# A change to a kernel

A Trainium2 kernel in raw Bass. Each change is traced through the code before it is run; then its result is given, and at the end why.

## The inputs

From the reference program:

~~~python
kernel_name = 'mk_flamingo_gated_d2_seqx_r4_af06a6'
~~~

The reference program's inputs, by name, type and shape:

~~~text
x: float32 [2, 1024, 256]
ctx_2048: float32 [2, 77, 512]
mask_BxS2_if0: int32 [2, 77]
g_xattn: float32 [2]
g_ffn: float32 [2]
L0_xattn_W_in: float32 [256, 256]
L0_xattn_b_in: float32 [256]
L0_xattn_g_res: float32 [256]
L0_xattn_g_init: float32 [512]
L0_ffn_Wr: float32 [256, 8]
L0_ffn_br: float32 [8]
L0_ffn_W1: float32 [8, 256, 1024]
L0_ffn_b1: float32 [8, 1024]
L0_ffn_W2: float32 [8, 1024, 256]
L0_ffn_b2: float32 [8, 256]
L1_xattn_w_qkv: float32 [768, 256]
L1_xattn_w_proj: float32 [256, 256]
L1_xattn_b_proj: float32 [256]
L1_ffn_gate_w: float32 [32, 256]
L1_ffn_w1: float32 [32, 256, 192]
L1_ffn_w3: float32 [32, 256, 192]
L1_ffn_w2: float32 [32, 192, 256]
L1_ffn_e_bias: float32 [32]
~~~

## The kernel

This version passes the check below. Parts that the changes do not touch are left out, as marked.

~~~python
from contextlib import ExitStack, contextmanager
import numpy as np
import concourse.bass as bass
from concourse import mybir
F32 = mybir.dt.float32
BF16 = mybir.dt.bfloat16
F16 = mybir.dt.float16
U32 = mybir.dt.uint32
I32 = mybir.dt.int32
ALU = mybir.AluOpType
ACT = mybir.ActivationFunctionType
AX = mybir.AxisListType
P = 128
B, S, D = 2, 1024, 256
DK = D // P
NTOK = B * S
NTILE = NTOK // P
TPB = S // P
CL, CD = 77, 512
HB = 512
# ... lines 21 to 27 stand in the diff
HEADS, HD = 16, D // 16
GH = 4
NGRP = B * HEADS // GH
KEYS = CL + S
MT = 1 + TPB
QB = (0, 0, 1, 1, 0, 2)
KB = (0, 1, 0, 1, 2, 0)
XCH = 4
CNTB, DEPB = 4, 3
QROWS = len(QB) * HD
AROWS = QROWS + 3
LN_EPS = 1e-5
RMS_EPS = 1e-5
PATCH_EPS = 1e-3
# ... lines 42 to 55 stand in the diff
    def __init__(self, eng, sem, carrier=None):
        self.eng, self.sem, self.base, self.k, self.it, self.per, self.carrier = eng, sem, 0, 0, None, 0, carrier
    def __call__(self, ins):
        self.k += 1
        ins.then_inc(self.sem, 1)
        at = self.base + self.k
        self.eng.wait_ge(self.sem, at if self.it is None else self.it * self.per + at)
        if self.carrier is not None:
            self.eng.sem_inc(self.carrier, 1)
    @contextmanager
    def turns(self, it, per, times):
        self.base, self.k, self.it, self.per = self.base + self.k, 0, it, per
        yield
        assert self.k == per, (self.k, per)
        self.base, self.k, self.it = self.base + per * times, 0, None
def tile_loop(eng, n, ring, body):
    for j in range(ring + 1):
        body(j, j % ring, j // ring, j == 0, False)
    turns = (n - 2 - ring) // ring
    with eng.Fori(1, 1 + turns) as t:
        for u in range(ring):
            body(t * ring + (1 + u), (1 + u) % ring, t + (1 + u) // ring, False, False)
    for j in range(1 + ring + turns * ring, n):
        body(j, j % ring, j // ring, False, j == n - 1)
def moments(ch, nc, stats, n, mean, var, ve, tmp, eps):
# ... lines 81 to 84 left out
    v.tensor_scalar(mean, tmp[0], 0.5, None, ALU.mult)
    ch(v.tensor_tensor(tmp[3], tmp[1], tmp[1], ALU.mult))
    ch(v.tensor_scalar(tmp[2], tmp[2], 1.0 / n, None, ALU.mult))
    ch(v.scalar_tensor_tensor(var, tmp[3], 0.25, tmp[2], ALU.mult, ALU.add))
    ch(v.tensor_scalar(ve, var, eps, None, ALU.add))
def make_env(nc, ctx, a, out):
    e = Memory()
    e.nc, e.a, e.out = nc, a, out
    def sb(name, shape, dt=F32):
        return ctx.enter_context(nc.sbuf_tensor(name, shape, dt))
    e.used = []
    def new_semaphore(name):
# ... lines 97 to 103 stand in the diff
    e.ident = sb("ident", [P, P])
    e.identb = sb("identb", [P, P], BF16)
    e.not_earlier = sb("not_earlier", [P, P], BF16)
    e.onesb = sb("onesb", [P, P], BF16)
    e.iota = sb("iota", [P, P])
    e.iota_p = sb("iota_p", [P, 1])
# ... lines 110 to 118 left out
    e.ebias = sb("ebias", [P, E1])
    e.expert = sb("expert", [1, P], I32)
    e.token_u = sb("token_u", [P, NT1 + RING1], U32)
# ... lines 122 to 124 left out
    e.xg = sb("xg", [P, RING1, D])
    e.ysb = sb("ysb", [P, RING1, D])
# ... lines 127 to 130 left out
    e.ps = ctx.enter_context(nc.psum_tensor("ps", [P, 8, HB], F32))
# ... lines 132 to 134 left out
    e.y = [dram("y0", [NTOK * K0 + P, D]), dram("y1", [NT1 * P, D])]
    e.qp = dram("q_parts", [3, D, NTOK], BF16)
    e.kp = dram("k_parts", [3, D, B, KEYS], BF16)
    def carve(off, shape, dt=F32, base=e.arena):
        n = int(np.prod(shape))
        words = n * (2 if dt in (BF16, F16) else 4) // 4
        v = base[:].rearrange("p a b -> p (a b)") if len(base.shape) == 3 else base[:]
        v = v[:, off // 4: off // 4 + words]
        if dt != F32:
            v = v.bitcast(dt)
        if len(shape) == 2:
            v = v.rearrange("p (a b) -> p a b", b=shape[1])
        if len(shape) == 3:
            v = v.rearrange("p (a b c) -> p a b c", b=shape[1], c=shape[2])
        if len(shape) == 4:
            v = v.rearrange("p (a b c d) -> p a b c d", b=shape[1], c=shape[2], d=shape[3])
        return v
# ... lines 152 to 159 stand in the diff
    e.wqkvT = carve(o, [DK, 3 * D]); o += DK * 3 * D * 4
    e.ctx = carve(o, [B, CD])[0:CL]; o += B * CD * 4
    e.b1T = carve(o, [E0 * HK0]); o += E0 * HK0 * 4
    e.wr = carve(o, [DK, E0]); o += DK * E0 * 4
    e.br = carve(o, [E0]); o += E0 * 4
    e.free0 = o
    e.dep = carve(o, [B, D]); o += B * D * 4
    e.plug = carve(o, [NTOK], BF16); o += NTOK * 2
    e.winT = carve(o, [DK, D]); o += DK * D * 4
    e.free1 = o
    o = TOP
    e.wprojT = carve(o, [DK, D]); o += DK * D * 4
    e.bproj = carve(o, [D]); o += D * 4
    e.gateT = carve(o, [DK, E1])
    return e
def prepare(e):
    nc, a, ps = e.nc, e.a, e.ps
    sem = e.sem
# ... lines 178 to 197 left out
    earlier = buf([CL])[0:CL]
# ... lines 199 to 213 left out
    turn = []
# ... lines 215 to 217 left out
    MIXER_TURNS = len(turn)
# ... lines 219 to 231 left out
    with nc.Block() as block:
        @block.sync
        def _(sp):
            def load(dst, src, loaded):
                sp.dma_start(dst, src, allow_slow_non_contiguous=True).then_inc(loaded, 16)
# ... lines 237 to 262 left out
            sp.dma_start(e.b2bc, a["L0_ffn_b2"].rearrange("e d -> (e d)").partition_broadcast(P).rearrange("p (e d) -> p e d", d=D)).then_inc(e.w0_in, 16)
            for ex in range(E0):
                sp.dma_start(e.w2[:, ex], a["L0_ffn_W2"][ex].rearrange("(k p) d -> p k d", p=P)).then_inc(e.w0_in, 16)
        @block.gpsimd
        def _(pool):
# ... lines 268 to 278 left out
            g.affine_select(out=e.ident[:], in_=e.ident[:], compare_op=ALU.not_equal, fill=1.0, base=0, pattern=[[-1, P]], channel_multiplier=1).then_inc(ident_set, 1)
# ... lines 280 to 291 left out
        def _(pe):
            def turns(first, end):
                for n in range(first, end):
                    src, rows = turn[n][0:2]
# ... lines 296 to 317 left out
        def _(act):
            def copies(first, end):
                for n in range(first, end):
                    rows, dst, scale = turn[n][1:]
# ... lines 322 to 330 left out
            at = MIXER_TURNS
# ... lines 332 to 391 left out
def depool_mixer(e):
    nc, ps, sem = e.nc, e.ps, e.sem
# ... lines 394 to 399 left out
    xT = e.carve(U * D * 4, [U, DK, P], base=e.scr)
    oh = e.carve(2 * U * D * 4, [U, P], base=e.scr)
    with nc.Block() as block:
# ... lines 403 to 444 left out
        def _(act):
            for i in range(NTILE + 2):
                if i < NTILE:
                    if i >= U:
                        act.wait_ge(xT_raw, i - U + 1)
                    nc.scalar.activation(xn[:, i % U, :], e.x[:, i, :], ACT.Identity, scale=e.rstd[:, i:i + 1], bias=e.shift[:, i:i + 1]).then_inc(xn_ready, 1)
                if i >= 2:
                    j = i - 2
                    act.wait_ge(xT_raw, j + 1)
                    if j >= U:
                        act.wait_ge(mixed_raw, j - U + 1)
                    nc.scalar.activation(xT[:, j % U, :, :].rearrange("p k t -> p (k t)"), ps[:, j % U, 0:D], ACT.Copy).then_inc(xT_ready, 1)
def router(e, layer):
    nc, ps, sem = e.nc, e.ps, e.sem
# ... lines 459 to 464 left out
    U, R = 4, 8
    stored = [sem(nm + f"xn_stored{r}") for r in range(R)]
    xn = e.carve(0, [R, D], base=e.scr)
    xT = e.carve(R * D * 4, [U, DK, P], base=e.scr)
    e.logits = e.carve(LOGITS_AT, [NTILE, ne], base=e.scr)
    with nc.Block() as block:
        @block.vector
        def _(dve):
            v = nc.vector
            ch = Chain(dve, step)
            moments(ch, nc, e.stats, D, e.mean[:], e.var[:], e.ve[:], [e.tmp[:, n, :] for n in range(4)], LN_EPS)
            v.engine_nop().then_inc(var_ready, 1)
            dve.wait_ge(std_ready, 1)
            ch(v.reciprocal(e.rstd[:], e.std[:]))
            v.scalar_tensor_tensor(e.shift[:], e.mean[:], -1.0, e.rstd[:], ALU.mult, ALU.mult).then_inc(rstd_ready, 1)
            for i in range(NTILE):
                dve.wait_ge(lg_raw, i + 1)
                if layer == 0:
                    v.tensor_tensor(e.logits[:, i, :], ps[:, U + i % U, 0:ne], e.br, ALU.add).then_inc(lg_done, 1)
                else:
                    v.tensor_copy(e.logits[:, i, :], ps[:, U + i % U, 0:ne]).then_inc(lg_done, 1)
        @block.scalar
        def _(act):
            def norm(i):
                if i >= R:
                    act.wait_ge(stored[i % R], 16)
                    act.wait_ge(xT_raw, i - R + 1)
                nc.scalar.activation(xn[:, i % R, :], e.x[:, i, :], ACT.Identity, scale=e.rstd[:, i:i + 1], bias=e.shift[:, i:i + 1]).then_inc(xn_ready, 1)
            act.wait_ge(var_ready, 1)
            nc.scalar.activation(e.std[:], e.ve[:], ACT.Sqrt).then_inc(std_ready, 1)
            act.wait_ge(rstd_ready, 1)
            for i in range(NTILE + 2):
                if i < NTILE:
                    norm(i)
                if i >= 2:
                    act.wait_ge(xT_raw, i - 1)
                    if i - 2 >= U:
                        act.wait_ge(lg_raw, i - 1 - U)
                    nc.scalar.activation(xT[:, (i - 2) % U, :, :].rearrange("p k t -> p (k t)"), ps[:, (i - 2) % U, 0:D], ACT.Copy).then_inc(xT_ready, 1)
        @block.sync
        def _(sp):
            for i in range(NTILE):
                sp.wait_ge(xn_ready, i + 1)
                sp.dma_start(e.xn[layer][i * P:(i + 1) * P, :], xn[:, i % R, :]).then_inc(stored[i % R], 16)
            for r in range(R):
                sp.wait_ge(stored[r], 16 * (NTILE // R))
# ... lines 511 to 528 left out
def route(e, layer):
    nc, ps, sem = e.nc, e.ps, e.sem
    ne, kk, nt = ((E0, K0, NT0), (E1, K1, NT1))[layer]
    nm = f"ro{layer}_"
    step, act_in, act_out, pool_step = (sem(nm + n) for n in ("step", "act_in", "act_out", "pool_step"))
# ... lines 534 to 553 left out
    sel, sig = (e.logits, None) if layer == 0 else (place, e.logits)
# ... lines 555 to 558 left out
    first = buf([1])
# ... lines 560 to 563 left out
    choice_rows = NTOK if layer == 0 else 0
    spare = buf([1])
    w = buf([NTILE, kk]); tot = buf([NTILE])
    row_i = buf([nt]).bitcast(I32); none = buf([nt]) if layer == 0 else None
    if layer == 0:
        row_is, col_is, off = ([buf([W, n]) for _ in range(2)] for n in (P, nt, P))
    else:
        row_is = [flat(place).bitcast(F16)[:, n * W * P:(n + 1) * W * P].rearrange("p (w c) -> p w c", c=P) for n in range(2)]
        col_is = [flat(upto_i).bitcast(F16)[:, n * W * nt:(n + 1) * W * nt].rearrange("p (w c) -> p w c", c=nt) for n in range(2)]
        off = [flat(work)[:, n * 2 * P:(n + 1) * 2 * P].rearrange("p (w c) -> p w c", c=P) for n in range(2)]
    def rows_before(t):
        return t // 2 * sum(WA) + t % 2 * WA[0]
# ... lines 576 to 586 stand in the diff
            g_.iota(row1, pattern=[[P, NTILE], [choice_rows, kk]], base=1, channel_multiplier=1, allow_small_or_imprecise_dtypes=True)
            g_.iota(minus_row1, pattern=[[-P, NTILE], [-choice_rows, kk]], base=-1, channel_multiplier=-1, allow_small_or_imprecise_dtypes=True)
            g_.iota(spare, pattern=[[0, 1]], base=NTOK * kk + 1, channel_multiplier=1, allow_small_or_imprecise_dtypes=True).then_inc(pool_step, 1)
        @block.scalar
        def _(act):
            act.wait_ge(act_in, 1)
            if layer == 0:
# ... lines 594 to 613 left out
        def _(dve):
            v = nc.vector
            ch = Chain(dve, step)
            if layer == 1:
                v.engine_nop().then_inc(act_in, 1)
# ... lines 619 to 628 left out
            if layer == 0:
                ch(v.tensor_tensor(w, top[:, :, 0:kk], bc(top[:, :, 0], kk), ALU.subtract))
                v.engine_nop().then_inc(act_in, 1)
# ... lines 632 to 670 left out
            for t in range(TURNS):
# ... lines 672 to 675 left out
                for u in range(WA[t % 2], W):
                    v.tensor_scalar(row_is[t % 2][:, u, :], e.iota[:], pf[:, q + u:q + u + 1], rf[:, q + u:q + u + 1], ALU.is_equal, ALU.mult).then_inc(col_ready, 1)
# ... lines 678 to 691 left out
        def _(pe):
# ... lines 693 to 696 left out
            for t in range(TURNS):
                for u in range(W):
# ... lines 699 to 705 left out
                    ins = nc.tensor.matmul(ps[:, 3, 0:nt], row_is[t % 2][:, u, :], col_is[t % 2][:, u, :], start=t == 0 and u == 0, stop=end)
                    ins.then_inc(token_raw if end else pick_used, 1)
            pe.wait_ge(first_ready, 1)
            nc.tensor.transpose(ps[0:1, 2, 0:P], first, e.ident[:]).then_inc(first_raw, 1)
def move_tiles(e, layer, block, gathered, tcol_ready, y_ready=None, y_stored=None):
    nt, ring = ((NT0, RING0), (NT1, RING1))[layer]
    carrier = e.sem(f"ga{layer}_carrier")
    LAG = 2 + ring
    @block.gpsimd
    def _(pool):
        def gather(j, r):
            pool.wait_ge(tcol_ready, j + 1)
            pool.sem_inc(carrier, 1)
            pool.indirect_dma_start(out=e.xg[:, r, :], out_offset=None, in_=e.xn[layer],
                                    in_offset=bass.IndirectOffsetOnAxis(ap=e.tcol[:, r:r + 1], axis=0)).then_inc(gathered[r], 16)
        def scatter(j, r):
# ... lines 722 to 725 left out
            if not (isinstance(j, int) and j == 0):
                pool.wait_ge(y_stored, j * 16)
                pool.sem_inc(carrier, 1)
            pool.indirect_dma_start(out=e.y[layer], out_offset=bass.IndirectOffsetOnAxis(ap=e.rcol[:, r:r + 1], axis=0),
                                    in_=e.ysb[:, r, :], in_offset=None).then_inc(y_stored, 16)
# ... lines 731 to 734 left out
        turns = (nt - head) // ring
# ... lines 736 to 743 left out
        if layer == 0:
            pool.wait_ge(y_stored, 16 * nt)
def token_column(e, dve, j, r, ready):
    e.nc.vector.tensor_copy(e.tcol[:, r:r + 1], e.token_u[:, bass.ds(j, 1)]).then_inc(ready, 1)
def experts0(e):
    nc, ps, sem = e.nc, e.ps, e.sem
# ... lines 750 to 752 left out
    y_raw, y_ready, tcol_ready = sem("e0_y_raw"), sem("e0_y_ready"), sem("e0_tcol_ready")
    y_stored = sem("e0_y_stored")
    w1_in = [sem(f"e0_w1_in{n}") for n in range(2)]
    xT = e.carve(0, [2, DK, P], base=e.scr)
    hT = e.carve(2 * DK * P * 4, [2, HK0, P], base=e.scr)
    w1 = e.w1
    HALF = HK0 // 2
    XB, HB0, YB = 0, 1, 5
    def at_least(j, n):
        return not isinstance(j, int) or j >= n
    def chunk(r, k):
        return ps[:, HB0 + r % 2 * 2 + k // HALF, (k % HALF) * P:(k % HALF + 1) * P]
    with nc.Block() as block:
        move_tiles(e, 0, block, gathered, tcol_ready, y_ready, y_stored)
        @block.sync
        def _(sp):
            def body(j, r, turn, first, last):
                ex = sp.value_load(e.expert[0:1, bass.ds(j, 1)], min_val=0, max_val=E0 - 1)
                if at_least(j, 2):
                    sp.wait_ge(h_raw, j * 2 - 2)
                sp.dma_start(w1[:, r % 2], e.a["L0_ffn_W1"][bass.ds(ex, 1)].rearrange("e (k p) h -> p (e k) h", p=P)).then_inc(w1_in[r % 2], 16)
            tile_loop(sp, NT0, RING0, body)
        @block.tensor
        def _(pe):
            pe.wait_ge(e.w0_in, 16 * (E0 + 1))
            def expert(j):
                return pe.value_load(e.expert[0:1, bass.ds(j, 1)], min_val=0, max_val=E0 - 1)
# ... lines 780 to 784 left out
            def up(j, r, turn):
                pe.wait_ge(w1_in[r % 2], turn * (RING0 // 2 * 16) + (r // 2 + 1) * 16)
                pe.wait_ge(xT_ready, j + 1)
                for n in range(HK0):
                    for k in range(DK):
                        ins = nc.tensor.matmul(chunk(r, n), w1[:, r % 2, k, n * P:(n + 1) * P], xT[:, r % 2, k, :], start=(k == 0), stop=(k == DK - 1))
                    if n % HALF == HALF - 1:
                        ins.then_inc(h_raw, 1)
            def down(j, r):
                ex = expert(j)
                if at_least(j, 2):
                    pe.wait_ge(y_ready, j - 1)
# ... lines 797 to 802 left out
                last.then_inc(y_raw, 1)
            def body(j, r, turn, first, last):
                up(j, r, turn)
                if not last:
                    turn_x(j + 1, (r + 1) % RING0, turn + (r + 1) // RING0)
                if not first:
                    down(j - 1, (r - 1) % RING0)
# ... lines 810 to 813 left out
        def _(act):
            def copy_x(j, r):
                act.wait_ge(x_turned, j + 1)
                nc.scalar.activation(xT[:, r % 2].rearrange("p k t -> p (k t)"), ps[:, XB, 0:D], ACT.Copy).then_inc(xT_ready, 1)
            def body(j, r, turn, first, last):
                if not last:
                    copy_x(j + 1, (r + 1) % RING0)
                ex = act.value_load(e.expert[0:1, bass.ds(j, 1)], min_val=0, max_val=E0 - 1)
                act.wait_ge(h_raw, j * 2 + 1)
                if at_least(j, 2):
                    act.wait_ge(y_raw, j - 1)
                for k in range(HALF):
                    nc.scalar.activation(hT[:, r % 2, k, :], chunk(r, k), ACT.Relu, bias=e.b1T[:, bass.ds(ex * HK0 + k, 1)]).then_inc(low_ready, 1)
            copy_x(0, 0)
            tile_loop(act, NT0, RING0, body)
        @block.vector
        def _(dve):
            v = nc.vector
            def out(j, r, turn, fresh):
                ex = dve.value_load(e.expert[0:1, bass.ds(j, 1)], min_val=0, max_val=E0 - 1)
                if not fresh:
                    dve.wait_ge(y_stored, j * 16 - (RING0 - 1) * 16)
                v.tensor_copy(e.rcol[:, r:r + 1], e.row_u[:, bass.ds(j, 1)])
                dve.wait_ge(y_raw, j + 1)
                v.tensor_tensor(e.ysb[:, r, :], ps[:, YB + r % 2, 0:D], e.b2bc[:, ex, :], ALU.add).then_inc(y_ready, 1)
# ... lines 839 to 842 left out
            def body(j, r, turn, first, last):
                ex = dve.value_load(e.expert[0:1, bass.ds(j, 1)], min_val=0, max_val=E0 - 1)
                dve.wait_ge(h_raw, j * 2 + 2)
                if at_least(j, 2):
                    dve.wait_ge(y_raw, j - 1)
                for k in range(HALF, HK0):
                    v.tensor_scalar(hT[:, r % 2, k, :], chunk(r, k), e.b1T[:, bass.ds(ex * HK0 + k, 1)], 0.0, ALU.add, ALU.max).then_inc(high_ready, 1)
                if not last:
                    next_column(j + 1, (r + 1) % RING0)
                if not first:
                    out(j - 1, (r - 1) % RING0, turn if r else turn - 1, isinstance(j, int) and j <= RING0)
            for j in range(RING0):
                token_column(e, dve, j, j, tcol_ready)
            next_column(0, 0)
            tile_loop(dve, NT0, RING0, body)
            out(NT0 - 1, (NT0 - 1) % RING0, (NT0 - 1) // RING0, False)
# ... lines 859 to 881 stand in the diff
                pe.wait_ge(gathered[r], turn * 16 + 16)
# ... lines 883 to 949 stand in the diff
            def out(j, r, turn):
                if at_least(j, RING1):
                    dve.wait_ge(y_stored[r], turn * 16)
                dve.wait_ge(y_raw, j + 1)
                v.tensor_copy(e.ysb[:, r, :], ps[:, YB + r % 2, 0:D]).then_inc(y_ready, 1)
            def next_column(j, r):
                if not isinstance(j, int) or j + RING1 < NT1:
# ... lines 957 to 966 stand in the diff
                    next_column(j + 1, (r + 1) % RING1)
            for j in range(RING1):
                token_column(e, dve, j, j, tcol_ready)
            next_column(0, 0)
# ... lines 971 to 984 stand in the diff
    nm = f"co{layer}_"
    U = 4
    got = [sem(nm + f"got{u}") for u in range(U)]
    step, added, stored = sem(nm + "step"), sem(nm + "added"), sem(nm + "stored")
    yg = e.carve(0, [U, kk, D], base=(e.scr, e.arena)[layer])
    TURNS = NTILE // U
    loads = 16 if layer == 0 else 16 * kk
    last_layer = layer == 1
    with nc.Block() as block:
        if layer == 0:
            @block.sync
            def _(sp):
                y = e.y[0][0:NTOK * kk, :].rearrange("(k i p) d -> p i k d", k=kk, p=P)
                def load(t):
                    for u in range(U):
                        i = t * U + u
                        if not isinstance(t, int):
                            sp.wait_ge(added, i - (U - 1))
                        sp.dma_start(yg[:, u, :, :], y[:, i, :, :]).then_inc(got[u], 16)
                load(0)
                with sp.Fori(1, TURNS) as t:
                    load(t)
        else:
            @block.gpsimd
            def _(pool):
                for i in range(NTILE):
                    u = i % U
                    if i >= U:
                        pool.wait_ge(added, i - (U - 1))
                    for k in range(kk):
                        pool.indirect_dma_start(out=yg[:, u, k, :], out_offset=None, in_=e.y[1],
                                                in_offset=bass.IndirectOffsetOnAxis(ap=e.slot_u[:, i, k:k + 1], axis=0)).then_inc(got[u], 16)
        @block.vector
        def _(dve):
            v = nc.vector
            if last_layer:
# ... lines 1021 to 1025 left out
                for k in range(kk):
                    ins = v.tensor_tensor(scores[:, k].rearrange("p (i e) -> p i e", e=E1), e.chosen[:, k], e.sig, ALU.mult)
                ch(ins)
                for k in range(kk):
                    ins = v.tensor_reduce(w[:, :, k], scores[:, k].rearrange("p (i e) -> p i e", e=E1), AX.X, ALU.add)
# ... lines 1031 to 1034 left out
            with dve.Fori(0, TURNS) as t:
                for pair in range(0, U, 2):
                    for k in range(kk):
                        for u in (pair, pair + 1):
# ... lines 1039 to 1043 left out
                            v.scalar_tensor_tensor(e.x[:, i, :], yg[:, u, k, :], e.gate[:, i, k:k + 1], e.x[:, i, :],
                                                   ALU.mult, ALU.add).then_inc(step if k < kk - 1 else added, 1)
# ... lines 1046 to 1052 left out
            def _(act):
                o = e.out.rearrange("b (t p) d -> p (b t) d", p=P)
                with act.Fori(0, NTILE) as i:
                    act.wait_ge(added, i + 1)
                    act.dma_start(o[:, i, :], e.x[:, i, :]).then_inc(stored, 16)
                act.wait_ge(stored, 16 * NTILE)
def attention_buffers(e):
    def place(start, end):
        at = [start]
# ... lines 1062 to 1087 left out
    e.att = e.carve(0, [NTILE, D], base=e.scr)
def project_qkv(e):
    nc, ps, sem, a = e.nc, e.ps, e.sem, e.a
# ... lines 1091 to 1094 left out
    e.loaded = [sem(f"at_loaded{u}") for u in range(2)]
# ... lines 1096 to 1099 left out
    CH = NTOK // HB
    kp = e.kp.rearrange("c (k p) b t -> k p b c t", p=P)
    SCALE = (float(HD) ** -0.5, 1.0)
    XB, VB, UB = 0, 2, 4
    with nc.Block() as block:
        @block.gpsimd
# ... lines 1106 to 1113 stand in the diff
                sp.wait_ge(unit_done, n + 1)
                sp.dma_start(kp[n % DK, :, n // DK, :, 0:CL], e.parts[1][:, n, :, 0:CL]).then_inc(stored[1][n], 16)
            for c in range(CH - 1):
                store_chunk(e, sp, c)
                if c * HB == S:
                    for n in range(4):
                        sp.wait_ge(stored[(c - 1) % 2][n], 16 * ((c + 1) // 2 + 1))
                    load_group(e, sp, 0, 0)
        @block.tensor
        def _(pe):
            for n in range(4):
                nc.tensor.transpose(ps[:, UB + n, 0:CL], e.ctx[:, n // DK, (n % DK) * P:(n % DK + 1) * P], e.ident[0:CL, 0:CL]).then_inc(unit_raw, 1)
            def turn(c):
                for u in range(U):
# ... lines 1128 to 1131 left out
                    for k in range(DK):
                        last = nc.tensor.transpose(ps[:, XB + i % 2, k * P:(k + 1) * P], e.xn_a[:, u, k * P:(k + 1) * P], e.ident[:])
# ... lines 1134 to 1154 left out
        def _(act):
# ... lines 1156 to 1163 left out
            def copy(c):
                for u in range(U):
                    i = c * U + u
                    act.wait_ge(xT_raw, i + 1)
                    nc.scalar.activation(e.xT_a[:, c % 2, :, u * P:(u + 1) * P], ps[:, XB + i % 2, 0:D].rearrange("p (k t) -> p k t", k=DK), ACT.Copy).then_inc(xT_ready, 1)
            def first_parts(c, w):
                for n in range(4):
# ... lines 1171 to 1174 left out
                    nc.scalar.activation(e.parts[c % 2][:, n, 0, 0:w], ps[:, UB + n, 0:w], ACT.Copy, scale=SCALE[n // DK] if c >= 0 else 1.0).then_inc(part0, 1)
            def second_parts(c, w):
                for n in range(4):
                    act.wait_ge(left1, (c + 1) * 4 + n + 1)
                    nc.scalar.activation(e.parts[c % 2][:, n, 1, 0:w], e.left[:, n, 0:w], ACT.Copy).then_inc(part1, 1)
# ... lines 1180 to 1194 left out
        def _(dve):
# ... lines 1196 to 1201 left out
            v.scalar_tensor_tensor(e.shift[:], e.mean[:], -1.0, e.rstd[:], ALU.mult, ALU.mult).then_inc(shift_ready, 1)
            for b in range(B):
                v.tensor_copy(e.v_all[0:CL, b, 0, :], e.ctx[:, b, D:2 * D])
            def left(c, w):
                for n in range(4):
# ... lines 1207 to 1209 left out
                    v.scalar_tensor_tensor(e.left[:, n, 0:w], ps[:, UB + n, 0:w], SCALE[n // DK] if c >= 0 else 1.0, e.parts[c % 2][:, n, 0, 0:w],
                                           ALU.mult, ALU.subtract).then_inc(left1, 1)
# ... lines 1212 to 1238 left out
def load_group(e, sp, g, u):
    qv = e.qp.rearrange("c (g h r) t -> c g r h t", h=GH, r=HD)
    kv = e.kp.rearrange("c (g h r) b t -> c g r h b t", h=GH, r=HD)
    b, gg = batch_of(g)
    for n, (cq, ck) in enumerate(zip(QB, KB)):
        rows = slice(n * HD, (n + 1) * HD)
        sp.dma_start(e.q_aug[u][rows, 0, :, :], qv[cq, gg, :, :, bass.ds(b * S, HB)]).then_inc(e.loaded[u], 16)
        sp.dma_start(e.k_aug[u][rows, :, 0:KEYS], kv[ck, gg, :, :, b, :]).then_inc(e.loaded[u], 16)
# ... lines 1247 to 1256 stand in the diff
LATE, NEXT, AHEAD = 0, 1, 2
HALF_AT, PREV_AT = MT + 1, 1
INVERT = 3
SPREAD = (2, 3, 4, 4, 3, 4, 3, 4, 4, 3, 3, 4, 4, 3, 4, 4, 4, 4)
SPLIT_AT = {LATE: 5, NEXT: 14}
# ... lines 1262 to 1264 left out
def attend(e):
    nc, ps, sem = e.nc, e.ps, e.sem
    loaded, q2_loaded = e.loaded, e.q2_loaded
# ... lines 1268 to 1274 left out
    MAXB, NMAXB, SB, NSB, AB, MB = 0, 3, 3, 3, 6, 7
# ... lines 1276 to 1315 left out
    class Odds:
        def __init__(self):
            self.base, self.n = 0, 0
        def at(self, base):
# ... lines 1320 to 1323 left out
    def projections_stored(eng):
        for n in range(2):
            for unit in range(4):
                eng.wait_ge(e.qkv_stored[n][unit], 16 * (NTOK // HB // 2 + n))
    with nc.Block() as block:
        @block.sync
        def _(sp):
# ... lines 1331 to 1338 left out
            def body(g, u, first, last):
                if not last:
                    if not first:
                        sp.wait_ge(s_raw, g * (GH * STEPS))
                    load_group(e, sp, g + 1, 1 - u)
                maxima(g, u, 1)
                if not last:
                    maxima(g + 1, 1 - u, 0)
            groups(sp, body)
        @block.gpsimd
        def _(pool):
# ... lines 1350 to 1370 left out
            def normalise(b, gg, c, count):
                pool.wait_ge(half_inverted, count)
                pool.sem_inc(carrier, 1)
                for t in range(HT):
                    ins = g_.tensor_tensor(e.att[:, b * TPB + (c * HT + t), bass.ds(gg * (GH * HD), GH * HD)].rearrange("p (h r) -> p h r", h=GH),
# ... lines 1376 to 1378 left out
                ins.then_inc(half_done, 1)
# ... lines 1380 to 1385 left out
            def body(g, u, first, last):
                if not last:
                    if not first:
                        pool.wait_ge(pv_done, g * STEPS)
                        pool.sem_inc(carrier, 1)
                    values(g + 1, 1 - u)
                if not first:
                    normalise(*batch_of(g - 1), 1, g * 2)
                negate(g, 1)
                normalise(*batch_of(g), 0, g * 2 + 1)
                if not last:
                    negate(g + 1, 0)
# ... lines 1398 to 1405 left out
        def _(pe):
# ... lines 1407 to 1420 left out
            def context_max(u, c, t):
                odd()
                for h in range(GH):
                    ins = nc.tensor.matmul(ps[:, MB, h * CL:(h + 1) * CL], e.q_aug[u][0:QROWS, c, h, t * P:(t + 1) * P],
# ... lines 1425 to 1430 left out
            def turn_half(count):
                pe.wait_ge(half_out, count)
                odd()
                for t in range(HT):
                    ins = nc.tensor.transpose(ps[:, MB, t * P:(t + 1) * P], e.oT[:, t * P:(t + 1) * P], e.ident[:])
                ins.then_inc(misc_raw, 1)
            def weigh(g, u, s):
                mt = s % MT
                k0, rows = key_rows(mt)
# ... lines 1440 to 1442 left out
                for h in range(GH):
                    ins = nc.tensor.matmul(ps[h * 32:h * 32 + HD + 1, AB, :], e.v_g[u][0:rows, mt, h, :], e.prob[s % 2][0:rows, h, :],
                                           start=(mt == 0), stop=(mt == MT - 1))
                ins.then_inc(pv_done, 1)
            def score(g, u, s, h):
                c, mt = divmod(s, MT)
                k0, rows = key_rows(mt)
# ... lines 1450 to 1465 left out
            def body(g, u, first, last):
# ... lines 1467 to 1469 left out
                for s in range(STEPS):
# ... lines 1471 to 1474 left out
                    def maxima(slot):
                        at = slot - skip
# ... lines 1477 to 1511 left out
        def _(act):
            odds = Odds()
            def out(count):
                act.wait_ge(pv_done, count * MT)
                nc.scalar.activation(e.oT, ps[:, AB, :], ACT.Copy).then_inc(half_out, 1)
            def turned(count):
# ... lines 1518 to 1521 left out
                nc.scalar.activation(e.sums, o[:, :, :, 0:HD + 1], ACT.Copy).then_inc(misc_done, 1)
            def body(g, u, first, last):
                odds.at(misc_before(g))
                for s in range(STEPS):
                    rows = key_rows(s % MT)[1]
                    for h in range(GH):
# ... lines 1528 to 1530 left out
                        nc.scalar.activation(e.prob[s % 2][0:rows, h, :], ps[0:rows, SB + (s * GH + h) % NSB, :], ACT.Exp).then_inc(p_ready, 1)
# ... lines 1532 to 1547 left out
        def _(dve):
# ... lines 1549 to 1559 left out
            def row_max(g, c):
                dve.wait_ge(max_done, g * (2 * MAXES) + (c + 1) * MAXES)
                dve.wait_ge(misc_done, odds.base + odds.n)
# ... lines 1563 to 1576 left out
            def body(g, u, first, last):
                odds.at(misc_before(g))
                before = maxima_before(g)
                for s in range(STEPS):
# ... lines 1581 to 1595 left out
                    for what, which, n in order:
# ... lines 1597 to 1599 left out
                        if what == "ctx":
# ... lines 1601 to 1603 left out
            odds.at(0)
# ... lines 1605 to 1613 left out
            groups(dve, body)
            invert(NGRP * 2, odds.next())
def next_of(g, u):
    return (g + 1 - (1 - u)) // 2
def project_out(e):
    nc, ps, sem, a = e.nc, e.ps, e.sem, e.a
    aT_raw, aT_ready, o_raw, biased, x_new = (sem("pj_" + n) for n in ("aT_raw", "aT_ready", "o_raw", "biased", "x_new"))
    U = 4
# ... lines 1622 to 1633 stand in the diff
                if i < NTILE:
                    if i >= U:
                        pe.wait_ge(aT_ready, i - U + 1)
                    for k in range(DK):
                        last = nc.tensor.transpose(ps[:, i % U, k * P:(k + 1) * P], e.att[:, i, k * P:(k + 1) * P], e.ident[:])
                    last.then_inc(aT_raw, 1)
                if i >= 2:
                    j = i - 2
                    pe.wait_ge(aT_ready, j + 1)
                    if j >= U:
                        pe.wait_ge(biased, j - U + 1)
                    for k in range(DK):
                        last = nc.tensor.matmul(ps[:, U + j % U, 0:D], aT[:, j % U, k, :], e.wprojT[:, k, :], start=(k == 0), stop=(k == DK - 1))
                    last.then_inc(o_raw, 1)
        @block.scalar
        def _(act):
            for i in range(NTILE):
                act.wait_ge(aT_raw, i + 1)
                if i >= U:
                    act.wait_ge(o_raw, i - U + 1)
                nc.scalar.activation(aT[:, i % U, :, :].rearrange("p k t -> p (k t)"), ps[:, i % U, 0:D], ACT.Copy).then_inc(aT_ready, 1)
        @block.vector
        def _(dve):
            v = nc.vector
            for i in range(NTILE + 2):
                if i < NTILE:
                    dve.wait_ge(o_raw, i + 1)
                    v.tensor_tensor(sums[:, i, :], ps[:, U + i % U, 0:D], e.bproj, ALU.add).then_inc(biased, 1)
                if 0 < i <= NTILE:
                    dve.wait_ge(biased, i)
                    v.scalar_tensor_tensor(e.x[:, i - 1, :], sums[:, i - 1, :], e.tg[:, 1:2], e.x[:, i - 1, :], ALU.mult, ALU.add).then_inc(x_new, 1)
                if i >= 2:
                    dve.wait_ge(x_new, i - 1)
                    v.bn_stats(e.stats[:, i - 2, :], e.x[:, i - 2, :])
# ... lines 1668 to 1690 left out
~~~

## The check

Each version is built for the chip and then run in the instruction-level simulator with its race detector on. The run must end, and the outputs must be finite and agree with the reference within bounds. A version can fail by a data race, a semaphore race, a deadlock, NaN or inf, wrong values, a read of memory that it has not written, or a refusal by the build. The simulator fills memory that was never written with NaN and refuses most reads of bytes that still belong to an earlier tile. The race detector takes semaphore waits and drains, with what follows from them, as order. Queue order serves between TensorE's matmuls and transposes, except in the row-tile case below; on another engine it does not order a compute instruction's write after an earlier compute instruction's read, whatever the distance. It also counts as data races, when nothing orders them, two engines on one PSUM bank and 32-partition quadrant, reads included; two matmuls from different row tiles of one tiling mode into one bank and quadrant; and two Pool instructions in which different Q7 cores both read or both write the same 16 partitions, the cores being counted from each operand's start partition. A wait on an engine's compute instruction covers its earlier compute instructions. Most reads of SBUF or PSUM bytes last written under another tensor's name are refused, padding included.

## Change 1, to the kernel above

~~~diff
--- before.py
+++ after.py
@@ -21,7 +21,6 @@
 E0, K0, H0 = 8, 2, 1024
 HK0 = H0 // P
 E1, K1, I1 = 32, 4, 192
-IH = I1 // 2
 NT0 = (NTOK * K0 - E0) // P + E0
 NT1 = (NTOK * K1 - E1) // P + E1
 RING0, RING1 = 4, 4
@@ -42,14 +41,15 @@
 W1_0, W2_0 = 0, E0 * DK * H0 * 4
 ARENA0_END = W2_0 + E0 * HK0 * D * 4
 W13_BYTES = DK * 2 * I1 * 4
-W2_1 = E1 * W13_BYTES
-ARENA = W2_1 + E1 * 2 * D * 4
+W2_1 = 0
+W13_1 = W2_1 + E1 * 2 * D * 4
+W2_TURN = 4
+ARENA = 163840
 E1_SCRATCH = 2 * 4 * D * 4
 LOGITS_AT = 3 * 4 * D * 4
 TOP = ARENA - (DK * D + D + DK * E1) * 4
-W2_TOP = (TOP - W2_1) // (2 * D * 4)
-EARLY = 26
-ATT0 = EARLY * W13_BYTES
+ATT0 = W13_1 + RING1 * W13_BYTES
+IA, IB = P, I1 - P
 class Memory:
     pass
 class Chain:
@@ -97,7 +97,7 @@
         e.used.append(nc.alloc_semaphore(name=name))
         return e.used[-1]
     e.sem = new_semaphore
-    e.w0_in, e.w13_early, e.w13_in, e.w2_in = (ctx.enter_context(nc.semaphore(n)) for n in ("w0_in", "w13_early", "w13_in", "w2_in"))
+    e.w0_in, e.w2_in = (ctx.enter_context(nc.semaphore(n)) for n in ("w0_in", "w2_in"))
     e.x = sb("x_resident", [P, NTILE, D])
     e.arena = sb("arena", [P, ARENA // 4])
     e.scr = sb("scratch", [P, NTILE * D])
@@ -152,8 +152,8 @@
     e.carve = carve
     e.w1 = carve(W1_0, [2, DK, H0])
     e.w2 = carve(W2_0, [E0, HK0, D])
-    e.w13 = carve(0, [E1, DK, 2 * I1])
     e.w2b = carve(W2_1, [E1, 2, D])
+    e.w13 = carve(W13_1, [RING1, DK, 2 * I1])
     o = e.b2_at = ARENA0_END
     e.b2bc = carve(o, [E0, D]); o += E0 * D * 4
     e.wqkv_at = o
@@ -576,11 +576,6 @@
     def bc(ap, n):
         return ap.unsqueeze(2).broadcast_to([P, ap.shape[1], n])
     with nc.Block() as block:
-        if layer == 1:
-            @block.sync
-            def _(sp):
-                for x in range(W2_TOP, E1):
-                    load_w2(e, sp, x)
         @block.gpsimd
         def _(pool):
             g_ = nc.gpsimd
@@ -859,23 +854,53 @@
 def experts1(e):
     nc, ps, sem = e.nc, e.ps, e.sem
     gathered = [sem(f"e1_gathered{r}") for r in range(RING1)]
+    w13_in = [sem(f"e1_w13_in{r}") for r in range(RING1)]
     x_turned, xT_ready = sem("e1_x_turned"), sem("e1_xT_ready")
-    gu_raw, silu_ready, a_ready, a_turned, aT_ready = (sem("e1_" + n) for n in ("gu_raw", "silu_ready", "a_ready", "a_turned", "aT_ready"))
+    gu_raw, silu_ready, h_ready = sem("e1_gu_raw"), sem("e1_silu_ready"), sem("e1_h_ready")
     y_raw, y_ready, tcol_ready = sem("e1_y_raw"), sem("e1_y_ready"), sem("e1_tcol_ready")
     y_stored = [sem(f"e1_y_stored{r}") for r in range(RING1)]
     o = 0
     xT = e.carve(o, [2, DK, P], base=e.scr); o += 2 * DK * P * 4
-    silu = e.carve(o, [2, I1], base=e.scr); o += 2 * I1 * 4
-    act_in = e.carve(o, [2, I1], base=e.scr); o += 2 * I1 * 4
-    aT = e.carve(o, [2, 2, P], base=e.scr); o += 2 * 2 * P * 4
+    silu = e.carve(o, [2, 2, P], base=e.scr); o += 2 * 2 * P * 4
+    hT = e.carve(o, [2, 2, P], base=e.scr); o += 2 * 2 * P * 4
     assert o <= E1_SCRATCH
-    XB, GB, TB, YB = 0, 2, 4, 6
+    XB, GB, UB, YB = 0, 2, 4, 6
+    LAG_Y = RING1 + 2
+    def chunk(r, n):
+        return ps[:, GB + r % 2, 0:P] if n == 0 else ps[:, UB + r % 2, (n - 1) * P:n * P]
     def at_least(j, n):
         return not isinstance(j, int) or j >= n
     def before(j, n):
         return not isinstance(j, int) or j < n
     with nc.Block() as block:
         move_tiles(e, 1, block, gathered, tcol_ready)
+        @block.sync
+        def _(sp):
+            def load(j, r):
+                ex = sp.value_load(e.expert[0:1, bass.ds(j, 1)], min_val=0, max_val=E1 - 1)
+                if at_least(j, RING1):
+                    sp.wait_ge(gu_raw, (j - RING1) * 2 + 2)
+                for at, name in ((0, "L1_ffn_w1"), (I1, "L1_ffn_w3")):
+                    sp.dma_start(e.w13[:, r, :, at:at + I1], e.a[name][bass.ds(ex, 1)].rearrange("e (k p) i -> p (e k) i", p=P)).then_inc(w13_in[r], 16)
+            def store(j, r):
+                sp.wait_ge(y_ready, j + 1)
+                sp.dma_start(e.y[1][bass.ds(j * P, P), :], e.ysb[:, r, :]).then_inc(y_stored[r], 16)
+            def body(j, r, turn, first, last):
+                load(j, r)
+                if at_least(j, LAG_Y):
+                    store(j - LAG_Y, (r - LAG_Y) % RING1)
+            for j in range(LAG_Y):
+                load(j, j % RING1)
+            turns = (NT1 - LAG_Y) // RING1
+            with sp.Fori(0, turns) as t:
+                for u in range(RING1):
+                    body(t * RING1 + (LAG_Y + u), (LAG_Y + u) % RING1, None, False, False)
+            for j in range(LAG_Y + turns * RING1, NT1):
+                body(j, j % RING1, None, False, False)
+            for j in range(NT1 - LAG_Y, NT1):
+                store(j, j % RING1)
+            for r in range(RING1):
+                sp.wait_ge(y_stored[r], 16 * ((NT1 - 1 - r) // RING1 + 1))
         @block.tensor
         def _(pe):
             def turn_x(j, r, turn):
@@ -883,67 +908,56 @@
                 for k in range(DK):
                     last = nc.tensor.transpose(ps[:, XB + r % 2, k * P:(k + 1) * P], e.xg[:, r, k * P:(k + 1) * P], e.ident[:])
                 last.then_inc(x_turned, 1)
-            def gate_up(j, r, ex):
+            def gate_up(j, r, turn):
+                pe.wait_ge(w13_in[r], turn * 32 + 32)
                 pe.wait_ge(xT_ready, j + 1)
-                for k in range(DK):
-                    ins = nc.tensor.matmul(ps[:, GB + r % 2, 0:2 * I1], xT[:, r % 2, k, :], e.w13[:, ex, k, :], start=(k == 0), stop=(k == DK - 1))
-                ins.then_inc(gu_raw, 1)
-            def turn_hidden(j, r):
-                pe.wait_ge(a_ready, j + 1)
-                for k in range(2):
-                    ins = nc.tensor.transpose(ps[0:IH, TB + r % 2, k * P:(k + 1) * P], act_in[:, r % 2, k * IH:(k + 1) * IH], e.ident[:])
-                ins.then_inc(a_turned, 1)
+                for n in range(3):
+                    for k in range(DK):
+                        ins = nc.tensor.matmul(chunk(r, n), e.w13[:, r, k, n * P:(n + 1) * P], xT[:, r % 2, k, :], start=(k == 0), stop=(k == DK - 1))
+                    if n != 1:
+                        ins.then_inc(gu_raw, 1)
             def down(j, r):
-                ex = expert(j)
+                ex = pe.value_load(e.expert[0:1, bass.ds(j, 1)], min_val=0, max_val=E1 - 1)
                 if at_least(j, 2):
                     pe.wait_ge(y_ready, j - 1)
-                pe.wait_ge(aT_ready, j + 1)
-                for k in range(2):
-                    last = nc.tensor.matmul(ps[:, YB + r % 2, 0:D], aT[0:IH, r % 2, k, :], e.w2b[0:IH, ex, k, :], start=(k == 0), stop=(k == 1))
+                pe.wait_ge(h_ready, j + 1)
+                for k, rows in enumerate((IA, IB)):
+                    last = nc.tensor.matmul(ps[:, YB + r % 2, 0:D], hT[0:rows, r % 2, k, :], e.w2b[0:rows, ex, k, :], start=(k == 0), stop=(k == 1))
                 last.then_inc(y_raw, 1)
-            def expert(j):
-                return pe.value_load(e.expert[0:1, bass.ds(j, 1)], min_val=0, max_val=E1 - 1)
             def body(j, r, turn, first, last):
-                gate_up(j, r, expert(j))
-                if at_least(j, 1):
-                    turn_hidden(j - 1, (r - 1) % RING1)
+                if at_least(j, 2):
+                    pe.wait_ge(h_ready, j - 1)
+                gate_up(j, r, turn)
                 if isinstance(j, int) and j == 2:
-                    pe.wait_ge(e.w2_in, 16 * E1)
+                    pe.wait_ge(e.w2_in, 32 * (E1 // W2_TURN))
                 if at_least(j, 2):
                     down(j - 2, (r - 2) % RING1)
                 if before(j, NT1 - 2):
                     turn_x(j + 2, (r + 2) % RING1, turn + (r + 2) // RING1)
             for j in range(2):
                 turn_x(j, j, 0)
-            pe.wait_ge(e.w13_early, 32 * EARLY // 2)
-            pe.wait_ge(e.w13_in, 32 * (E1 - EARLY))
             tile_loop(pe, NT1, RING1, body)
-            turn_hidden(NT1 - 1, (NT1 - 1) % RING1)
             for j in (NT1 - 2, NT1 - 1):
                 down(j, j % RING1)
         @block.scalar
         def _(act):
             def copy_x(j, r):
                 act.wait_ge(x_turned, j + 1)
+                if at_least(j, 2):
+                    act.wait_ge(gu_raw, (j - 2) * 2 + 2)
                 nc.scalar.activation(xT[:, r % 2].rearrange("p k t -> p (k t)"), ps[:, XB + r % 2, 0:D], ACT.Copy).then_inc(xT_ready, 1)
-            def copy_hidden(j, r):
-                act.wait_ge(a_turned, j + 1)
+            def body(j, r, turn, first, last):
                 if at_least(j, 2):
-                    act.wait_ge(y_raw, j - 1)
-                nc.scalar.activation(aT[0:IH, r % 2].rearrange("p k t -> p (k t)"), ps[0:IH, TB + r % 2, 0:2 * P], ACT.Copy).then_inc(aT_ready, 1)
-            def body(j, r, turn, first, last):
-                act.wait_ge(gu_raw, j + 1)
-                if at_least(j, 2):
-                    act.wait_ge(a_ready, j - 1)
-                nc.scalar.activation(silu[:, r % 2], ps[:, GB + r % 2, 0:I1], ACT.Silu).then_inc(silu_ready, 1)
-                if at_least(j, 1):
-                    copy_hidden(j - 1, (r - 1) % RING1)
+                    act.wait_ge(h_ready, j - 1)
+                act.wait_ge(gu_raw, j * 2 + 1)
+                nc.scalar.activation(silu[:, r % 2, 0, :], chunk(r, 0), ACT.Silu).then_inc(silu_ready, 1)
+                act.wait_ge(gu_raw, j * 2 + 2)
+                nc.scalar.activation(silu[0:IB, r % 2, 1, :], chunk(r, 1)[0:IB], ACT.Silu).then_inc(silu_ready, 1)
                 if before(j, NT1 - 2):
                     copy_x(j + 2, (r + 2) % RING1)
             for j in range(2):
                 copy_x(j, j)
             tile_loop(act, NT1, RING1, body)
-            copy_hidden(NT1 - 1, (NT1 - 1) % RING1)
         @block.vector
         def _(dve):
             v = nc.vector
@@ -957,10 +971,12 @@
                     dve.wait_ge(x_turned, j + 1)
                     token_column(e, dve, j + RING1, r, tcol_ready)
             def body(j, r, turn, first, last):
-                dve.wait_ge(silu_ready, j + 1)
+                dve.wait_ge(silu_ready, j * 2 + 2)
                 if at_least(j, 2):
-                    dve.wait_ge(a_turned, j - 1)
-                v.tensor_tensor(act_in[:, r % 2], ps[:, GB + r % 2, I1:2 * I1], silu[:, r % 2], ALU.mult).then_inc(a_ready, 1)
+                    dve.wait_ge(y_raw, j - 1)
+                v.tensor_tensor(hT[0:IB, r % 2, 0, :], chunk(r, 1)[IB:P], silu[0:IB, r % 2, 0, :], ALU.mult)
+                v.tensor_tensor(hT[IB:P, r % 2, 0, :], chunk(r, 2)[0:IB], silu[IB:P, r % 2, 0, :], ALU.mult)
+                v.tensor_tensor(hT[0:IB, r % 2, 1, :], chunk(r, 2)[IB:P], silu[0:IB, r % 2, 1, :], ALU.mult).then_inc(h_ready, 1)
                 if at_least(j, 2):
                     out(j - 2, (r - 2) % RING1, turn if r >= 2 else turn - 1)
                 if not last:
@@ -971,14 +987,6 @@
             tile_loop(dve, NT1, RING1, body)
             for j in (NT1 - 2, NT1 - 1):
                 out(j, j % RING1, j // RING1)
-        @block.sync
-        def _(sp):
-            def body(j, r, turn, first, last):
-                sp.wait_ge(y_ready, j + 1)
-                sp.dma_start(e.y[1][bass.ds(j * P, P), :], e.ysb[:, r, :]).then_inc(y_stored[r], 16)
-            tile_loop(sp, NT1, RING1, body)
-            for r in range(RING1):
-                sp.wait_ge(y_stored[r], 16 * ((NT1 - 1 - r) // RING1 + 1))
 def combine(e, layer):
     nc, sem = e.nc, e.sem
     kk = (K0, K1)[layer]
@@ -1106,8 +1114,8 @@
         def _(pool):
             nc.gpsimd.memset(e.k_aug[0][QROWS:AROWS, :, :], 1.0).then_inc(ones_set, 1)
             pool.wait_ge(ones_set, 1)
-            for ex in range(0, EARLY, 2):
-                load_w13(e, pool, ex, e.w13_early, 2)
+            for ex in range(0, E1, W2_TURN):
+                load_w2(e, pool, ex)
         @block.sync
         def _(sp):
             for n in range(4):
@@ -1247,10 +1255,9 @@
     for n, cq in enumerate(QB):
         sp.dma_start(e.q_aug[u][n * HD:(n + 1) * HD, 1, :, :], qv[cq, gg, :, :, bass.ds(b * S + HB, HB)]).then_inc(e.q2_loaded[u], 16)
 def load_w2(e, eng, ex):
-    eng.dma_start(e.w2b[0:IH, ex, :, :], e.a["L1_ffn_w2"][ex].rearrange("(k p) d -> p k d", p=IH)).then_inc(e.w2_in, 16)
-def load_w13(e, eng, ex, loaded, n=1):
-    for at, name in ((0, "L1_ffn_w1"), (I1, "L1_ffn_w3")):
-        eng.dma_start(e.w13[:, ex:ex + n, :, at:at + I1], e.a[name][ex:ex + n].rearrange("e (k p) i -> p e k i", p=P)).then_inc(loaded, 16)
+    w = e.a["L1_ffn_w2"][ex:ex + W2_TURN]
+    eng.dma_start(e.w2b[0:IA, ex:ex + W2_TURN, 0, :], w[:, 0:IA].rearrange("e p d -> p e d")).then_inc(e.w2_in, 16)
+    eng.dma_start(e.w2b[0:IB, ex:ex + W2_TURN, 1, :], w[:, IA:I1].rearrange("e p d -> p e d")).then_inc(e.w2_in, 16)
 STEPS = 2 * MT
 HT = TPB // 2
 MAXES = 2 * GH * HT
@@ -1622,12 +1629,6 @@
     sums = e.att
     aT = e.ysb[:].rearrange("p u (k t) -> p u k t", k=DK)
     with nc.Block() as block:
-        @block.sync
-        def _(sp):
-            for ex in range(EARLY, E1):
-                load_w13(e, sp, ex, e.w13_in)
-            for ex in range(W2_TOP):
-                load_w2(e, sp, ex)
         @block.tensor
         def _(pe):
             for i in range(NTILE + 2):
~~~

### Trace

1. Hunks in order.
 - IH is dropped. W2_1 becomes 0, W13_1 follows it, ARENA is a literal, ATT0 moves, and IA, IB = 128, 64.
 - Semaphores w13_early and w13_in are dropped.
 - e.w13 becomes a four-slot ring, [RING1, DK, 384]; e.w2b sits at 0.
 - route loses its sync block for layer 1.
 - experts1: new w13_in[r] and h_ready. The a_ready, a_turned and aT_ready trio goes. Hidden units are computed transposed, in banks GB 2,3 and UB 4,5. SP loads w13 per tile and stores y six tiles late.
 - project_qkv: Pool loads w2b in 8 turns. load_w2 is rewritten and load_w13 removed. project_out loses its sync block.

2. Arena bytes. W13_BYTES = 2·2·192·4 = 3072. Before, W2_1 was 98304 and ARENA 98304 + 65536 = 163840, the new literal exactly, so TOP stays 160512. Layer-0 carving runs 131072 + 8192 + 6144 + 4096 + 256 + 64 + 32 = 149856, then 2048 + 4096 + 2048 = 158048, below TOP. Now w2b is 0..65536, w13 is 65536..77824, and ATT0 = 77824 against 79872 before. The attention buffer bounds are in left-out lines; their start moves down 2048 bytes, which gives room.

3. Do the early w2b loads hit live bytes? Pool writes 0..65536 during project_qkv. The old Pool loads wrote 0..79872 at the same place in the program, so that range was already free there. The w13 ring at 65536..77824 lies below ATT0 and is first written in experts1. The layer-1 combine puts yg on arena 0..16384 after experts1's block, under the same tensor name. No overlap appears.

4. Scratch: xT 2·2·128·4 = 2048, silu 2048, hT 2048, total 6144, below E1_SCRATCH 8192.

5. w2 loads. `w[:, 0:IA].rearrange("e p d -> p e d")` gives [128,4,256], matching `e.w2b[0:IA, ex:ex + W2_TURN, 0, :]`. The second is w[:, 128:192], giving [64,4,256] at k = 1. There are 8 turns with two DMAs of 16, so 256. `pe.wait_ge(e.w2_in, 32 * (E1 // W2_TURN))` = 256, the full total, so no partial count can satisfy it. It stands at j == 2, before down(0).

6. Hidden algebra. The columns of w13 are gate 0..191, then up 0..191.
 - Chunk 0 is gate 0..127.
 - Chunk 1 is gate 128..191 on partitions 0..63 and up 0..63 on 64..127.
 - Chunk 2 is up 64..127, then up 128..191.
 The first product pairs chunk1[64:128] with silu[0:64,0]: units 0..63. The second pairs chunk2[0:64] with silu[64:128,0]: units 64..127. The third pairs chunk2[64:128] with silu[0:64,1]: units 128..191, landing in hT[0:64,1]. down pairs these with w2b k=0 over 128 rows and k=1 over 64 rows. Every partition read was written.

7. Are these products legal? Each tensor_tensor has one PSUM and one SBUF input. The Trainium skill's VectorE page ties both the hang and the build refusal to SBUF inputs starting in different quadrants, and only one SBUF input exists here. Starts are 0 or 64 with 64 partitions, and output dtype is fp32. They are legal by that rule.

8. PSUM groups. In UB + r%2, chunk 1 finishes both k before chunk 2's start=True. The skill's PSUM page says the start clears bits and not data, so chunk 1 survives. down accumulates K=128 and then K=64 into one bank. Do these count as different row tiles of one tiling mode? Both start at row 0 and have different tile sizes, so they are not two row tiles of one mode; queue order serves.

9. gu_raw rises after n=0 and n=2: tile 0 gives 1, 2 and tile j gives 2j+1, 2j+2. At 2j+1 ACT reads only bank GB + r%2 while PE writes UB. At 2j+2 ACT reads UB, and DVE waits `silu_ready, j * 2 + 2` before reading UB, so ACT and DVE never share it. PE rewrites these banks for tile j after `pe.wait_ge(h_ready, j - 1)`, which covers tile j-2. h_ready sits on the third DVE product and covers the two without an increment.

10. Reuse of SBUF slots.
 - silu[r%2]: ACT waits h_ready j-1, so its reader for j-2 has finished.
 - hT[r%2]: DVE waits y_raw j-1, so down(j-2) is complete.
 - xT[r%2]: copy_x(j+2) waits gu_raw 2j+2, the last matmul of tile j.
 - XB bank: turn_x(j+2) follows gate_up(j), which waited xT_ready j+1.
 The YB banks keep the y_ready j-1 wait.

11. w13 ring. Loads 0..3 go freely; load 4 waits gu_raw 2 and load 5 waits 4. Load j waits 2(j-4)+2, the last matmul of gate_up(j-4). That PE tile had already waited for w13_in[r] to reach its full previous total. So the next 32 increments belong to one load, and `turn * 32 + 32` needs both DMAs. A middle tile j=50 uses r=2, turn 12, wait 416 = 13 loads of 32. The last tile j=94 uses r=2, turn 23, wait 768 = 24 loads (2, 6, ..., 94). No ambiguous wait.

12. SP loop. NT1 = 8160//128 + 32 = 95. Prefix 0..5; turns = 89//4 = 22, covering j = 6..93; then 94. Stores are 0..88 in the bodies and 89..94 after. Slot (r-6)%4 matches j-6. Final waits: r=0 24·16, r=3 (91//4+1)=23·16, equal to the stores made.

13. Can the late store deadlock? DVE out(j), in body j+2, needs store(j-4). SP reaches that in body j+2 after load(j+2), which needs gate_up(j-2). That precedes DVE body j+2. In numbers: out(4) needs store(0), behind load(6), which needs gate_up(2). Going the other way, gate_up(j) needs load(j), which sits behind store(j-7) and thus out(j-7), from DVE body j-5. All edges point to earlier tiles.

14. PE against DVE: h(j) needs y_raw j-1 from down(j-2), issued in PE body j after gate_up(j), which needs only h(j-2). down(j-2) needs y_ready j-3, out(j-4), issued in DVE body j-2. The order is acyclic. At the end, h(94) needs down(92) in PE body 94; down(93) and down(94) follow, and down(94) waits y_ready 93 from out(92) in DVE body 94.

15. Removed blocks carried no waits of their own. Their semaphores have no printed reader left, though left-out lines cannot be checked. The expert-indexed DMA has the shape used in experts0: [128, 1·2, 192] onto [128, 2, 192].

16. No fault was found. The riskiest accesses are the cross-partition DVE products, closed by each having a single SBUF input, and the reused w13 slot, closed by `sp.wait_ge(gu_raw, (j - RING1) * 2 + 2)`. What remains is the unseen attention placement. The forecast is a pass.

Verdict before the run: it passes the check (chance of passing: 82 in 100).

### Result

The version passed the check. It also gave the right result on a Trainium2 chip.

## Why change 1 passed

A near version failed with a data race:

~~~text
PsumBankConflict: PSUM bank conflict (core 0): Activation READ(ps) and the earlier PE WRITE(ps) both use PSUM bank 2, partitions 0-31, and nothing orders them: the earlier instruction is PE instruction #3529 and engine Activation is only synchronized with PE instructions through #3525.
Prior Instruction I-11974 :  PE Matmult out=[dt.float32@ps_set+1280:[[4096, 128], [1, 128]]] in=[dt.float32@scratch_set+128:[[4096, 128], [1, 128]], dt.float32@arena_set+17024:[[40960, 128], [1, 128]]] start_tensor_calc=False stop_tensor_calc=True tile_size=(128, 128) tile_position=(0, 0)  update:S[e1_gu_raw]++1
[cut]
~~~

From that version to this one (the hunks that bear on the fault; 2 others are left out):

~~~diff
--- before.py
+++ after.py
@@ -865,6 +865,8 @@
     hT = e.carve(o, [2, 2, P], base=e.scr); o += 2 * 2 * P * 4
     assert o <= E1_SCRATCH
-    XB, GB, YB = 0, 2, 4
+    XB, GB, UB, YB = 0, 2, 4, 6
     LAG_Y = RING1 + 2
+    def chunk(r, n):
+        return ps[:, GB + r % 2, 0:P] if n == 0 else ps[:, UB + r % 2, (n - 1) * P:n * P]
     def at_least(j, n):
         return not isinstance(j, int) or j >= n
@@ -912,6 +914,7 @@
                 for n in range(3):
                     for k in range(DK):
-                        ins = nc.tensor.matmul(ps[:, GB + r % 2, n * P:(n + 1) * P], e.w13[:, r, k, n * P:(n + 1) * P], xT[:, r % 2, k, :], start=(k == 0), stop=(k == DK - 1))
-                    ins.then_inc(gu_raw, 1)
+                        ins = nc.tensor.matmul(chunk(r, n), e.w13[:, r, k, n * P:(n + 1) * P], xT[:, r % 2, k, :], start=(k == 0), stop=(k == DK - 1))
+                    if n != 1:
+                        ins.then_inc(gu_raw, 1)
             def down(j, r):
                 ex = pe.value_load(e.expert[0:1, bass.ds(j, 1)], min_val=0, max_val=E1 - 1)
@@ -942,13 +945,13 @@
                 act.wait_ge(x_turned, j + 1)
                 if at_least(j, 2):
-                    act.wait_ge(gu_raw, (j - 2) * 3 + 3)
+                    act.wait_ge(gu_raw, (j - 2) * 2 + 2)
                 nc.scalar.activation(xT[:, r % 2].rearrange("p k t -> p (k t)"), ps[:, XB + r % 2, 0:D], ACT.Copy).then_inc(xT_ready, 1)
             def body(j, r, turn, first, last):
                 if at_least(j, 2):
                     act.wait_ge(h_ready, j - 1)
-                act.wait_ge(gu_raw, j * 3 + 1)
-                nc.scalar.activation(silu[:, r % 2, 0, :], ps[:, GB + r % 2, 0:P], ACT.Silu).then_inc(silu_ready, 1)
-                act.wait_ge(gu_raw, j * 3 + 2)
-                nc.scalar.activation(silu[0:IB, r % 2, 1, :], ps[0:IB, GB + r % 2, P:2 * P], ACT.Silu).then_inc(silu_ready, 1)
+                act.wait_ge(gu_raw, j * 2 + 1)
+                nc.scalar.activation(silu[:, r % 2, 0, :], chunk(r, 0), ACT.Silu).then_inc(silu_ready, 1)
+                act.wait_ge(gu_raw, j * 2 + 2)
+                nc.scalar.activation(silu[0:IB, r % 2, 1, :], chunk(r, 1)[0:IB], ACT.Silu).then_inc(silu_ready, 1)
                 if before(j, NT1 - 2):
                     copy_x(j + 2, (r + 2) % RING1)
~~~

The change could most easily have broken where ACT starts Silu while PE is still computing the same tile. In the near version all three blocks went to `ps[:, GB + r % 2, n * P:(n + 1) * P]`, each with its own increment. ACT was released at `j * 3 + 1`, while blocks 1 and 2 were still being written to that bank.

The message fits. `ps_set+1280` is bank 2 (start 1024) plus 256, the n=2 block. `arena_set+17024` is 16384 + 384 + 256, slot 0, k=1, n=2. PE instruction #3529 is that block's last matmul. If the six matmuls are numbered consecutively, #3525 ends n=0, so the reader is likely the first Silu.

Here `chunk` puts n=0 in `GB + r % 2` and n=1, 2 in `UB + r % 2`. `if n != 1:` removes the middle increment, so bank UB is released only when both its blocks are done. ACT reads it after `act.wait_ge(gu_raw, j * 2 + 2)`. DVE follows through `silu_ready, j * 2 + 2`, and PE returns after `pe.wait_ge(h_ready, j - 1)`.

The deciding rule, one bank and quadrant for one engine at a time, comes from the message. The Trainium skill's PSUM page agrees and reports a hardware collision error, even for disjoint columns.

The trace in hindsight. The forecast was right. Step 9 decided it: it separates GB from UB, counts gu_raw as 2j+1 and 2j+2, and closes the return of PE with h_ready.

Step 15 is false: "Removed blocks carried no waits of their own". The removed experts1 sync block had `sp.wait_ge(y_ready, j + 1)` and the final `y_stored` waits; both stand again in the new SP block, as steps 12 and 13 used. The route and project_out blocks had none. The next sentence of step 15, that their semaphores have no printed reader left, is false as well: PE still waits on `e.w2_in`, which `load_w2` raised in the route and project_out blocks, and `y_ready` and `y_stored` still have waits. Of the weight-load semaphores, only `w13_early` and the old `e.w13_in` lost their printed readers.

Step 16 names the DVE products and the w13 slot as riskiest, whereas the near run failed on the bank shared by PE and ACT. Steps 2 and 16 left the attention placement to left-out lines; the pass settles that doubt for the simulator, and the correct chip run agrees.

To carry over. When a change lets a reader start after part of a tile's matmuls, check that the matmuls still to come write another PSUM bank or another 32-partition quadrant, not merely other columns, and that the increment which releases a bank and quadrant follows the last write there.
